# A change to a kernel

A Trainium2 kernel in Tile. Each change is traced through the code before it is run; then its result is given, and at the end why.

## The inputs

From the reference program:

~~~python
kernel_name = 'mk_xattn_ffn_d2_seqx_r8_9b742b'
~~~

The reference program's inputs, by name, type and shape:

~~~text
x: float32 [128, 64, 128]
ctx_1024: float32 [128, 64, 128]
mask_SxS2_ik0: int32 [64, 64]
mask_Bx1x1xS2_if1: int32 [128, 1, 1, 64]
L0_xattn_Wq: float32 [128, 128]
L0_xattn_bq: float32 [128]
L0_xattn_Wk: float32 [128, 128]
L0_xattn_bk: float32 [128]
L0_xattn_Wv: float32 [128, 128]
L0_xattn_bv: float32 [128]
L0_xattn_Wo: float32 [128, 128]
L0_xattn_bo: float32 [128]
L0_ffn_Wr: float32 [8, 128]
L0_ffn_Wqkv: float32 [8, 128, 384]
L0_ffn_Wo: float32 [8, 128, 128]
L1_xattn_sa_wq: float32 [128, 128]
L1_xattn_sa_bq: float32 [128]
L1_xattn_sa_wk: float32 [128, 128]
L1_xattn_sa_bk: float32 [128]
L1_xattn_sa_wv: float32 [128, 128]
L1_xattn_sa_bv: float32 [128]
L1_xattn_sa_wo: float32 [128, 128]
L1_xattn_sa_bo: float32 [128]
L1_xattn_ca_wq: float32 [128, 128]
L1_xattn_ca_bq: float32 [128]
L1_xattn_ca_wk: float32 [128, 128]
L1_xattn_ca_bk: float32 [128]
L1_xattn_ca_wv: float32 [128, 128]
L1_xattn_ca_bv: float32 [128]
L1_xattn_ca_wo: float32 [128, 128]
L1_xattn_ca_bo: float32 [128]
L1_xattn_ff_w1: float32 [128, 512]
L1_xattn_ff_b1: float32 [512]
L1_xattn_ff_w2: float32 [512, 128]
L1_xattn_ff_b2: float32 [128]
L1_xattn_g1: float32 [128]
L1_xattn_b1: float32 [128]
L1_xattn_g2: float32 [128]
L1_xattn_b2: float32 [128]
L1_xattn_g3: float32 [128]
L1_xattn_b3: float32 [128]
L1_ffn_router_w: float32 [16, 128]
L1_ffn_bias: float32 [16]
L1_ffn_gate_w: float32 [16, 128, 128]
L1_ffn_up_w: float32 [16, 128, 128]
L1_ffn_down_w: float32 [16, 128, 128]
L1_ffn_sh_gate_w: float32 [128, 256]
L1_ffn_sh_up_w: float32 [128, 256]
L1_ffn_sh_down_w: float32 [256, 128]
~~~

## The kernel

This version passes the check below. Parts that the changes do not touch are left out, as marked.

~~~python
import math
from contextlib import ExitStack, contextmanager
import numpy as np
import concourse.bass as bass
import concourse.tile as tile
from concourse import mybir
from concourse.masks import make_identity
from concourse._compat import with_exitstack
F32 = mybir.dt.float32
I32 = mybir.dt.int32
AF = mybir.ActivationFunctionType
ALU = mybir.AluOpType
AX = mybir.AxisListType
PSUM = bass.MemoryType.PSUM
DRAM = bass.MemoryType.DRAM
P = 128
S = 64
NB = 8
CH = NB * S
T = CH // P
NH = 16
HD = P // NH
NP = NH // 2
NR = 4
E0 = 8
KT = 8
ROT = 64
E1 = 16
NG, TKG, TOPK = 4, 2, 4
EPG = E1 // NG
NEG = -1.0e30
HUGE = 3.0e38
VECS = [
    "L0_xattn_bq", "L0_xattn_bk", "L0_xattn_bv",
# ... lines 35 to 38 left out
ROWS = [
    "L0_xattn_bo", "L1_xattn_sa_bo", "L1_xattn_ca_bo", "L1_xattn_ff_b2",
    "L1_xattn_g1", "L1_xattn_b1", "L1_xattn_g2", "L1_xattn_b2", "L1_xattn_g3", "L1_xattn_b3",
]
MATS = [
    "L0_xattn_Wq", "L0_xattn_Wk", "L0_xattn_Wv", "L0_xattn_Wo",
    "L1_xattn_sa_wq", "L1_xattn_sa_wk", "L1_xattn_sa_wv", "L1_xattn_sa_wo",
    "L1_xattn_ca_wq", "L1_xattn_ca_wk", "L1_xattn_ca_wv", "L1_xattn_ca_wo",
]
C_M4, C_BM, C_RK, C_COS, C_SIN, C_TRI, C_END = 0, 4, 132, 134, 198, 262, 518
def rearranged(a, pattern, **sizes):
    sides = []
    for side in pattern.split("->"):
        groups, inside = [], False
        for w in side.replace("(", " ( ").replace(")", " ) ").split():
            if w in "()":
                inside = w == "("
                groups += [[]] if inside else []
            elif inside:
                groups[-1].append(w)
            else:
                groups.append([w])
        sides.append(groups)
    left, right = sides
    for g, n in zip(left, a.shape):
        known = math.prod(sizes[w] for w in g if w in sizes)
        sizes.update({w: n // known for w in g if w not in sizes})
    names = [w for g in left for w in g]
    a = a.reshape([sizes[w] for w in names]).transpose([names.index(w) for g in right for w in g])
    return a.reshape([math.prod(sizes[w] for w in g) for g in right])
class Banks:
    def __init__(self, pool, slots):
        self.tile, self.slots = pool.tile, slots
class Buf:
    def __init__(self, pool, shape, name, tag, slots, dtype, real=None, turn=None):
        self.name, self.turn, self.line = name, turn, False
        self.pool, self.shape, self.tag, self.slots, self.dtype, self.real = pool, shape, tag, slots, dtype, real
        self.writers, self.readers, self.left, self.free_at, self.slot = [], [], 0, 0.0, None
class View:
    def __init__(self, buf, shadow, steps=()):
        self.buf, self.shadow, self.steps = buf, shadow, steps
    def __getitem__(self, k):
        return View(self.buf, self.shadow[k], self.steps + (("__getitem__", (k,), {}),))
    def rearrange(self, pattern, **kw):
        return View(self.buf, rearranged(self.shadow, pattern, **kw), self.steps + (("rearrange", (pattern,), kw),))
    def unsqueeze(self, i):
        return View(self.buf, np.expand_dims(self.shadow, i), self.steps + (("unsqueeze", (i,), {}),))
    def to_broadcast(self, shape):
        return View(self.buf, np.broadcast_to(self.shadow, shape), self.steps + (("to_broadcast", (shape,), {}),))
    def place(self):
        v = self.buf.real
        for name, args, kw in self.steps:
            v = getattr(v, name)(*args, **kw)
        return v
def elements(v):
    shape = v.shadow.shape if isinstance(v, View) else v.shape
    return math.prod(shape[1:])
def large(v):
    if isinstance(v, View):
        return not isinstance(v.buf.pool, Banks) and elements(v) > 1
    return hasattr(v, "shape") and elements(v) > 1
class Op:
    def __init__(self, n, engine, chunk):
        self.n, self.engine, self.chunk = n, engine, chunk
        self.calls, self.us, self.late, self.mode = [], 0.0, 0.1, None
        self.deps, self.then, self.waits, self.ready, self.start, self.end = set(), [], 0, 0.0, 0.0, 0.0
        self.bufs, self.news, self.line_up, self.done = [], [], [], False
class Plan:
    def __init__(self, tc, window, prompt=(), pace=0):
        self.prompt, self.pace = prompt, pace
        self.tc, self.nc, self.window = tc, tc.nc, window
        self.ops, self.chunk, self.group = [], 0, None
        self.tags, self.turns = {}, {}
        nc = tc.nc
        self.V, self.A, self.G, self.T, self.Y = (
            Recorder(self, e, n) for e, n in ((nc.vector, "V"), (nc.scalar, "A"), (nc.gpsimd, "G"), (nc.tensor, "T"), (nc.sync, "Y"))
        )
    def new(self, pool, shape, name, slots=None, dtype=F32, tag=None, in_turn=False):
        tag = name if tag is None else tag
        slots = pool.slots[tag] if isinstance(pool, Banks) else slots
        turn = None
        if in_turn:
            turn = self.turns.setdefault(tag, [0, 0])
            turn[0] += 1
            turn = (turn, turn[0])
        return View(Buf(pool, shape, name, tag, slots, dtype, turn=turn), np.broadcast_to(np.int8(0), shape))
    def held(self, tile):
        return View(Buf(None, list(tile.shape), None, None, 0, None, tile), np.broadcast_to(np.int8(0), list(tile.shape)))
    @contextmanager
    def one(self, us=None, line_up=()):
        self.group = []
        yield
        calls, self.group = self.group, None
        op = self._add(calls, us)
        op.line_up = [v.buf for v in line_up]
        for b in op.line_up:
            b.line = True
    def record(self, engine, eng, method, args, kw):
        call = (engine, eng, method, args, kw)
        if self.group is not None:
            self.group.append(call)
        else:
            self._add([call], None)
# ... lines 142 to 148 left out
        for engine, _, method, args, kw in calls:
# ... lines 150 to 180 left out
    def free_slots(self, b):
        return self.tags.setdefault((id(b.pool), b.tag), [0.0] * b.slots)
    def leaves(self, op, b):
        return all(
            all(d.done or b in d.bufs for d in x.deps) and all(min(self.free_slots(n)) < math.inf for n in x.news)
            for x in op.then if b in x.bufs
        )
    def run(self):
# ... lines 189 to 265 left out
        for op in order:
            for b in op.news:
                b.real = b.pool.tile(b.shape, b.dtype, name=b.name, tag=f"{b.tag}.{b.slot}", bufs=1)
# ... lines 269 to 274 left out
class Recorder:
    def __init__(self, plan, eng, name):
        self.plan, self.eng, self.name = plan, eng, name
    def __getattr__(self, method):
        return lambda *args, **kw: self.plan.record(self.name, self.eng, method, args, kw)
def duration(engine, method, out, args, kw):
    n = elements(out)
    if engine == "T":
# ... lines 283 to 286 left out
        one = max(0.00084 * n, 0.00087 * max(m, 64))
# ... lines 288 to 291 left out
    ins = [v for v in (*args[1:], *kw.values()) if hasattr(v, "shape") or isinstance(v, View)]
    n = max([n, *map(elements, ins)])
    if engine == "A":
        scaled = hasattr(kw.get("scale"), "shape") or isinstance(kw.get("scale"), View)
        return (0.35 if scaled else 0.06) + n * 0.00083, 0.2, None
    if engine == "V":
        return 0.06 + n / 960 + (0.12 if method == "tensor_scalar" and len(ins) == 3 and n > P else 0.0), 0.15, None
    if kw.get("op") == ALU.pow or ALU.pow in args:
        return 1.0, 0.1, None
    whole = [v for v in ins if isinstance(v, View) and not any(k[0] == "to_broadcast" for k in v.steps)]
    return 0.1 + n * (0.0023 if len(whole) > 1 and min(map(elements, whole)) == n else 0.0019), 0.1, None
@with_exitstack
def two_layers(ctx: ExitStack, tc: tile.TileContext, a: dict, out: bass.AP):
    nc = tc.nc
    n_seq = a["x"].shape[0]
    NCH = n_seq // NB
    const = ctx.enter_context(tc.tile_pool(name="const", bufs=1))
    kept = ctx.enter_context(tc.tile_pool(name="kept", bufs=1, space=DRAM))
    ident = const.tile([P, P], F32, name="ident")
    make_identity(nc, ident)
    cst = const.tile([P, C_END], F32, name="cst")
    nc.sync.dma_start(out=cst, in_=a["consts"])
    vec = const.tile([P, len(VECS) + 4], F32, name="vec")
    nc.sync.dma_start(out=vec, in_=a["vecs"])
    col = {n: vec[:, i : i + 1] for i, n in enumerate(VECS)}
    ff_b1 = [vec[:, len(VECS) + i : len(VECS) + i + 1] for i in range(4)]
    mats = const.tile([P, len(MATS), P], F32, name="mats")
    nc.scalar.dma_start(out=mats, in_=a["mats"].rearrange("m i o -> i m o"))
    mat = {n: mats[:, i, :] for i, n in enumerate(MATS)}
    rows_t = const.tile([P, len(ROWS), P], F32, name="rows_t")
    nc.scalar.dma_start(out=rows_t, in_=a["rows"].unsqueeze(0).to_broadcast([P, len(ROWS), P]))
    row = {n: rows_t[:, i, :] for i, n in enumerate(ROWS)}
    over_t = lambda r: r.unsqueeze(1).to_broadcast([P, T, P])
    ones = const.tile([P, S], F32, name="ones")
    nc.vector.memset(ones, 1.0)
    powers = const.tile([P, 4], F32, name="powers")
    for i, v in enumerate((-0.5, 0.5, 1.0e-5, -1.0)):
        nc.vector.memset(powers[:, i : i + 1], v)
    x_mid = [kept.tile([P, T, P], F32, name=f"xm{c}", tag=f"xm{c}") for c in range(NCH)]
    c_mid = [kept.tile([P, CH], F32, name=f"cm{c}", tag=f"cm{c}") for c in range(NCH)]
    def normed(pl, src, sb, affine=False, role="", n=3):
        V, A, G = pl.V, pl.A, pl.G
        st = pl.new(sb, [P, T, 6], "ln_st", 2, tag="ln_st" + role)
        mv = pl.new(sb, [P, T, 2], "ln_mv", 2, tag="ln_mv" + role)
        for t in range(T):
            V.bn_stats(st[:, t], src[:, t])
        for t in range(T):
            V.bn_aggr(mv[:, t], st[:, t])
        rs = pl.new(sb, [P, T], "ln_rs", 2, tag="ln_rs" + role)
        same = lambda i: powers[:, i : i + 1].to_broadcast([P, T])
        if affine:
            G.tensor_tensor(rs, mv[:, :, 1], same(1), ALU.pow)
            G.tensor_tensor(rs, rs, same(2), ALU.add)
            V.reciprocal(rs, rs)
        else:
            G.tensor_tensor(rs, mv[:, :, 1], same(2), ALU.add)
            G.tensor_tensor(rs, rs, same(0), ALU.pow)
        off = pl.new(sb, [P, T], "ln_off", 2, tag="ln_off" + role)
        G.tensor_tensor(off, mv[:, :, 0], rs, ALU.mult)
        G.tensor_tensor(off, off, same(3), ALU.mult)
        z = pl.new(sb, [P, T, P], "z", n, tag="z" + role)
        for t in range(T):
            A.activation(z[:, t], src[:, t], AF.Identity, bias=off[:, t : t + 1], scale=rs[:, t : t + 1])
        return z
    def turned(pl, src, sb, ps, tag, gamma=None, beta=None, dst=None, role="", n=2):
        p = pl.new(ps, [P, CH], "tr_ps", tag=tag)
        with pl.one():
            for t in range(T):
                pl.T.transpose(p[:, t * P : (t + 1) * P], src[:, t], ident)
        if dst is None:
            dst = pl.new(sb, [P, CH], "zT", n, tag="zT" + role)
        if gamma is None:
            pl.A.copy(dst, p)
        else:
            pl.V.tensor_scalar(dst, p, gamma, beta, ALU.mult, ALU.add)
        return dst
    V1 = HD + 1
    class Attention:
        def __init__(self, pl, pool, ps, n_v, n_kx, s, t, o="o"):
            one = pool("at1")
            self.pl, self.sb, self.ps, self.n_kx, self.s, self.t, self.o = pl, pool("at2"), ps, n_kx, s, t, o
            v_bd = [one.tile([P, NB, NP, 2 * V1], F32, name=f"v_bd{i}", tag=f"v_bd{i}") for i in range(n_v)]
# ... lines 374 to 379 left out
            for w in ("L0_xattn_", "L1_xattn_sa_", "L1_xattn_ca_"):
                self.bk[w] = one.tile([P, NR], F32, name=f"bk{len(self.bk)}", tag=f"bk{len(self.bk)}")
                nc.vector.tensor_scalar(self.bk[w], cst[:, C_M4 : C_M4 + NR], col[w + "bk"], None, ALU.mult)
            self.n = 0
        def run(self, c, zT, kvT, w, resid, dst, mask=None, role=""):
# ... lines 385 to 388 left out
            V, A, G, T_ = pl.V, pl.A, pl.G, pl.T
# ... lines 390 to 475 left out
    def biases(m, raw):
        nc.vector.tensor_copy(m, raw)
        nc.vector.tensor_scalar(m, m, 0.0, NEG, ALU.is_equal, ALU.mult)
    def query_key_mask(pool, src):
        raw = pool.tile([P, S], I32, name="qk_raw")
        for j in range(2):
            nc.sync.dma_start(out=raw[j * S : (j + 1) * S], in_=src)
        m = pool.tile([P, S], F32, name="qk_m")
        biases(m, raw)
        return lambda t: m.unsqueeze(1).unsqueeze(1).to_broadcast([P, 2, NR, S])
    def key_mask(pl, sb, c, src):
        raw = pl.new(sb, [P, T, S], "k_raw", 1, dtype=I32)
        two = src[c * NB : (c + 1) * NB].rearrange("(t j) k -> j t k", j=2)
        for j in range(2):
            pl.Y.dma_start(out=raw[j * S : (j + 1) * S], in_=two[j].unsqueeze(0).to_broadcast([S, T, S]))
        m = pl.new(sb, [P, T, S], "k_m", 2, in_turn=True)
        pl.V.tensor_copy(m, raw)
        pl.V.tensor_scalar(m, m, 0.0, NEG, ALU.is_equal, ALU.mult)
        return lambda t: m[:, t : t + 2].unsqueeze(2).to_broadcast([P, 2, NR, S])
    def routed_attention(x):
        NS = 2 * NB
        with ExitStack() as st:
            pool = lambda name, bufs=1, **kw: st.enter_context(tc.tile_pool(name=name, bufs=bufs, **kw))
            one, sb = pool("ra1"), pool("ra2")
            ps = banks(pool, a=4, b=4)
            pl = Plan(tc, 3)
            V, A, G, T_ = pl.V, pl.A, pl.G, pl.T
            wqkv = one.tile([P, E0, 3 * P], F32, name="wqkv")
            nc.sync.dma_start(out=wqkv, in_=a["L0_ffn_Wqkv"].rearrange("e i j -> i e j"))
            wo = one.tile([P, E0, P], F32, name="ra_wo")
            nc.scalar.dma_start(out=wo, in_=a["L0_ffn_Wo"].rearrange("e j i -> j e i"))
            wr = one.tile([P, 2 * P - E0], F32, name="wr")
            nc.vector.memset(wr, 0.0)
            nc.sync.dma_start(out=wr[:, P - E0 : P], in_=a["L0_ffn_WrT"])
            spread = one.tile([P, P, KT], F32, name="spread")
            nc.vector.tensor_copy(spread, ident.unsqueeze(2).to_broadcast([P, P, KT]))
            def route(g):
                z = [normed(pl, xs[2 * g + i], sb) for i in range(2)]
                zT = [turned(pl, t, sb, ps, "b") for t in z]
                psl = pl.new(ps, [P, S], "psl", tag="b")
                with pl.one():
                    for j in range(NS):
                        T_.matmul(
                            psl, lhsT=wr[:, P - E0 - E0 * j : 2 * P - E0 - E0 * j],
                            rhs=zT[j // NB][:, (j % NB) * S : (j % NB + 1) * S], start=j == 0, stop=j == NS - 1,
                        )
                rows = pl.new(sb, [P, 2, S], "rows", 2)
                sig = rows[:, 1, :]
                A.activation(sig, psl, AF.Sigmoid)
                top = pl.new(sb, [P, KT], "top", 1)
                V.max(out=top, in_=sig)
                left = pl.new(sb, [P, S], "left", 1)
                V.match_replace(out=left, in_to_replace=top, in_values=sig, imm_value=-1.0)
                taken = pl.new(sb, [P, S], "taken", 1)
                V.tensor_scalar(taken, left, 0.0, None, ALU.is_lt)
                cum = pl.new(sb, [P, S], "cum", 1)
                V.tensor_tensor_scan(cum, ones[:, :S], taken, 0.0, ALU.mult, ALU.add)
                V.tensor_tensor(rows[:, 0, :], cum, taken, ALU.mult)
                return z, rows
            def slots(t):
                return t.rearrange("p (e b r) -> p b e r", e=E0, b=NB)
            def natural(t):
                return t.rearrange("p (b e r) -> p b e r", e=E0, b=NB)
            xs = [pl.held(t) for t in x]
            na = lambda shape, name: pl.new(ps, shape, name, tag="a")
            nb = lambda shape, name: pl.new(ps, shape, name, tag="b")
            ns = lambda shape, name, n=2: pl.new(sb, shape, name, n)
            for c in range(NCH):
                pl.chunk = c
                if c % 2 == 0:
                    zs, rows = route(c // 2)
                z = zs[c % 2]
                psr = na([P, 4, 2, S], "psr")
                with pl.one():
                    for t in range(4):
                        at = (c % 2) * S + 16 * t
                        T_.matmul(
                            psr[:, t].rearrange("p u s -> p (u s)"),
                            lhsT=spread[:, at : at + 16, :].rearrange("p a r -> p (a r)"),
                            rhs=rows.rearrange("p u s -> p (u s)"), start=True, stop=True,
                        )
                hot = ns([P, 4, 2, S], "hot")
                for b2 in range(2):
                    V.tensor_scalar(
                        hot[:, :, b2, :], psr[:, :, 0, :], cst[:, C_RK + b2 : C_RK + b2 + 1], None, ALU.is_equal
                    )
                gated = ns([P, 4, 2, S], "gated")
                for b2 in range(2):
                    V.tensor_tensor(gated[:, :, b2, :], hot[:, :, b2, :], psr[:, :, 1, :], ALU.mult)
                psh = na([P, 4, P], "psh")
                with pl.one():
                    for t in range(4):
                        T_.transpose(psh[:, t], hot[:, t].rearrange("p u s -> p (u s)"), ident)
                hotT = ns([P, 4, P], "hotT")
                A.copy(hotT, psh)
                psg = na([P, CH], "psg")
                with pl.one():
                    for t in range(4):
                        T_.matmul(psg[:, t * P : (t + 1) * P], lhsT=z[:, t], rhs=hotT[:, t], start=True, stop=True)
                xg = ns([P, CH], "xg")
                V.tensor_copy(slots(xg), natural(psg))
                trig = []
                for name, at in (("cosg", C_COS), ("sing", C_SIN)):
                    pc = na([ROT, CH], f"ps_{name}")
                    T_.matmul(pc, lhsT=cst[:, at : at + ROT], rhs=hotT.rearrange("p t s -> p (t s)"), start=True, stop=True)
                    t = ns([ROT, CH], name)
                    V.tensor_copy(slots(t), natural(pc))
                    trig.append(t)
                rot = []
                for u in range(3):
                    p3 = na([P, CH], f"ps3{u}")
                    with pl.one():
                        for e in range(E0):
                            T_.matmul(
                                p3[:, e * S : (e + 1) * S], lhsT=wqkv[:, e, u * P : (u + 1) * P],
                                rhs=xg[:, e * S : (e + 1) * S], start=True, stop=True,
                            )
                    r = ns([P, CH], f"rot{u}")
                    if u == 2:
                        A.copy(r, p3)
                    else:
                        sw = ns([ROT, CH], f"sw{u}")
                        A.copy(sw[0 : ROT // 2], p3[ROT // 2 : ROT])
                        A.copy(sw[ROT // 2 : ROT], p3[0 : ROT // 2])
                        A.copy(r[ROT:P], p3[ROT:P])
                        V.tensor_tensor(r[0:ROT], trig[0], p3[0:ROT], ALU.mult)
                        G.tensor_tensor(sw, sw, trig[1], ALU.mult)
                        V.tensor_tensor(r[0:ROT], r[0:ROT], sw, ALU.add)
                    rot.append(r)
                pss, psv = nb([P, 4, P], "ra_pss"), nb([P, 4, P], "ra_psv")
                with pl.one():
                    for t in range(4):
                        cut = slice(t * P, (t + 1) * P)
                        T_.matmul(pss[:, t], lhsT=rot[0][:, cut], rhs=rot[1][:, cut], start=True, stop=True)
                with pl.one():
                    for t in range(4):
                        T_.transpose(psv[:, t], rot[2][:, t * P : (t + 1) * P], ident)
                v = ns([P, 4, P], "ra_v")
                A.copy(v, psv)
                sc = ns([P, 4, P], "sc")
                V.scalar_tensor_tensor(
                    sc, pss, 1.0 / math.sqrt(P), cst[:, C_BM : C_BM + P].unsqueeze(1).to_broadcast([P, 4, P]), ALU.mult, ALU.add
                )
                mx = ns([P, 4], "ra_mx")
                V.tensor_reduce(mx, sc, AX.X, ALU.max)
                G.tensor_tensor(sc, sc, mx.unsqueeze(2).to_broadcast([P, 4, P]), ALU.subtract)
                A.activation(sc, sc, AF.Exp)
                su = ns([P, 4], "ra_su")
                V.tensor_reduce(su, sc, AX.X, ALU.add)
                V.reciprocal(su, su)
                G.tensor_tensor(sc, sc, su.unsqueeze(2).to_broadcast([P, 4, P]), ALU.mult)
# ... lines 627 to 643 left out
                V.tensor_copy(natural(xp), slots(psp))
                psy = nb([P, 4, P], "psy")
                with pl.one():
                    for t in range(4):
                        T_.transpose(psy[:, t], xp[:, t * P : (t + 1) * P], ident)
                y = ns([P, 4, P], "y")
                A.copy(y, psy)
                psz = nb([P, T, P], "psz")
                with pl.one():
                    for t in range(4):
                        T_.matmul(
                            psz[:, t], lhsT=gated[:, t].rearrange("p u s -> p (u s)"), rhs=y[:, t], start=True, stop=True
                        )
                V.tensor_tensor(xs[c], xs[c], psz, ALU.add)
                pl.Y.dma_start(out=pl.held(x_mid[c]), in_=xs[c])
            pl.run()
    def second_layer():
        with ExitStack() as st:
            pool = lambda name, bufs=1, **kw: st.enter_context(tc.tile_pool(name=name, bufs=bufs, **kw))
            one, sb, dram = pool("la1"), pool("la2"), pool("la_d", space=DRAM)
            ps = banks(pool, a=4, m=3, y=1)
            pl = Plan(tc, 5, prompt="m", pace=25)
            decoder = decoder_block(pl, pool, one, sb, ps)
            experts = expert_layer(pl, one, sb, dram, ps)
            for c in range(NCH):
                pl.chunk = c
                x = pl.new(sb, [P, T, P], "x", 5)
                pl.Y.dma_start(out=x, in_=pl.held(x_mid[c]))
                cT = pl.new(sb, [P, CH], "cT", 3)
                pl.Y.dma_start(out=cT, in_=pl.held(c_mid[c]))
                decoder(c, x, cT)
                experts(c, x)
            pl.run()
    def decoder_block(pl, pool, one, sb, ps):
        w1 = one.tile([P, 4, P], F32, name="w1")
        nc.sync.dma_start(out=w1, in_=a["L1_xattn_ff_w1"].rearrange("i (f o) -> i f o", f=4))
        w2 = one.tile([P, 4, P], F32, name="w2")
        nc.scalar.dma_start(out=w2, in_=a["L1_xattn_ff_w2"].rearrange("(f i) o -> i f o", f=4))
        shift = one.tile([P, 2, P], F32, name="shift")
        nc.vector.tensor_tensor(shift[:, 0], row["L1_xattn_b1"], row["L1_xattn_ca_bo"], ALU.add)
        nc.vector.tensor_tensor(shift[:, 1], row["L1_xattn_b2"], row["L1_xattn_ff_b2"], ALU.add)
        qk = query_key_mask(one, a["mask_SxS2_ik0"])
        attend = Attention(pl, pool, ps, 2, 1, ("a",) * NR, "m", "a")
        def moved(zn, gamma, shift, role):
            r = pl.new(sb, [P, T, P], "r", 1, tag="r" + role)
            pl.G.tensor_tensor(r, zn, over_t(gamma), ALU.mult)
            pl.G.tensor_tensor(r, r, over_t(shift), ALU.add)
            return r
        def run(c, x, cT):
            z = normed(pl, x, sb, role="0", n=1)
            zT = turned(pl, z, sb, ps, "m", role="0", n=1)
            r = pl.new(sb, [P, T, P], "r", 2, tag="r0")
            pl.G.tensor_tensor(r, z, over_t(row["L1_xattn_sa_bo"]), ALU.add)
            attend.run(c, zT, zT, "L1_xattn_sa_", r, r, qk, "0")
            z = normed(pl, r, sb, affine=True, role="1", n=1)
            zT = turned(pl, z, sb, ps, "m", col["L1_xattn_g1"], col["L1_xattn_b1"], role="1", n=1)
            r = moved(z, row["L1_xattn_g1"], shift[:, 0], "1")
            km = key_mask(pl, sb, c, a["mask_Bx1x1xS2_if1"])
            attend.run(c, zT, cT, "L1_xattn_ca_", r, r, km, "1")
            z = normed(pl, r, sb, affine=True, role="2", n=1)
            zT = turned(pl, z, sb, ps, "m", col["L1_xattn_g2"], col["L1_xattn_b2"], role="2", n=1)
            r = moved(z, row["L1_xattn_g2"], shift[:, 1], "2")
            h = []
            for f in range(4):
                ph = pl.new(ps, [P, CH], "ph", tag="m")
                pl.T.matmul(ph, lhsT=w1[:, f], rhs=zT, start=True, stop=True)
                h.append(pl.new(sb, [P, CH], "h", 1, tag=f"h{f}"))
                pl.A.activation(h[f], ph, AF.Relu, bias=ff_b1[f])
            po = pl.new(ps, [P, T, P], "po", tag="m")
            with pl.one():
                for t in range(T):
                    for f in range(4):
                        pl.T.matmul(po[:, t], lhsT=h[f][:, t * P : (t + 1) * P], rhs=w2[:, f], start=f == 0, stop=f == 3)
            pl.V.tensor_tensor(r, r, po, ALU.add)
            r = moved(normed(pl, r, sb, affine=True, role="3", n=1), row["L1_xattn_g3"], row["L1_xattn_b3"], "3")
            pl.G.tensor_tensor(x, x, r, ALU.add)
        return run
    def expert_layer(pl, one, sb, dram, ps):
        wg = one.tile([P, E1 + 2, P], F32, name="wg")
        wu = one.tile([P, E1 + 2, P], F32, name="wu")
        wd = one.tile([P, E1 + 2, P], F32, name="wd")
# ... lines 725 to 730 left out
        rw = one.tile([P, E1], F32, name="rw")
        nc.sync.dma_start(out=rw, in_=a["L1_ffn_router_wT"])
        bias = one.tile([P, E1], F32, name="r_bias")
        nc.sync.dma_start(out=bias, in_=a["L1_ffn_bias"].unsqueeze(0).to_broadcast([P, E1]))
        tri = cst[:, C_TRI : C_TRI + E1 * E1].rearrange("p (i j) -> p i j", i=E1)
        V, A, G, T_ = pl.V, pl.A, pl.G, pl.T
        def rank(v, n, name):
            dims = [P, T, n, n]
            other, own = v.unsqueeze(2).to_broadcast(dims), v.unsqueeze(3).to_broadcast(dims)
            gt = pl.new(sb, dims, f"{name}_gt", 2)
            eq = pl.new(sb, dims, f"{name}_eq", 2)
            V.tensor_tensor(gt, other, own, ALU.is_gt)
            V.tensor_tensor(eq, other, own, ALU.is_equal)
            G.tensor_tensor(eq, eq, tri[:, :n, :n].unsqueeze(1).to_broadcast(dims), ALU.mult)
            V.tensor_tensor(gt, gt, eq, ALU.add)
            r = pl.new(sb, [P, T, n], f"{name}_r", 2)
            V.tensor_reduce(r, gt, AX.X, ALU.add)
            return r
        def route(z):
            psl = pl.new(ps, [P, T, E1], "r_psl", tag="m")
            with pl.one():
# ... lines 752 to 811 left out
        def run(c, x):
            zT = turned(pl, normed(pl, x, sb, role="4", n=1), sb, ps, "m", role="4")
            all_w = route(zT)
            py = pl.new(ps, [P, CH], "y")
            for e in range(E1 + 2):
                ph = pl.new(ps, [P, CH], "gate", tag="m")
                T_.matmul(ph, lhsT=wg[:, e], rhs=zT, start=True, stop=True)
                pu = pl.new(ps, [P, CH], "up", tag="m")
                T_.matmul(pu, lhsT=wu[:, e], rhs=zT, start=True, stop=True)
                g = pl.new(sb, [P, CH], "mo_g", 3, in_turn=True)
                A.activation(g, ph, AF.Silu)
                if e < E1:
                    G.tensor_tensor(g, g, all_w[e], ALU.mult)
                act = pl.new(sb, [P, CH], "mo_a", 3, in_turn=True)
                V.tensor_tensor(act, g, pu, ALU.mult)
                T_.matmul(py, lhsT=wd[:, e], rhs=act, start=e == 0, stop=e == E1 + 1)
            yT = pl.new(sb, [P, CH], "yT", 1)
            A.copy(yT, py)
            pt = pl.new(ps, [P, T, P], "pt", tag="m")
            with pl.one():
                for t in range(T):
                    T_.transpose(pt[:, t], yT[:, t * P : (t + 1) * P], ident)
            V.tensor_tensor(x, x, pt, ALU.add)
            pl.Y.dma_start(out=pl.held(tokens(out, c)), in_=x)
        return run
    def banks(pool, **slots):
        ps = pool("banks", space=PSUM)
        return Banks(ps, slots)
    def tokens(t, c):
        return t[c * NB : (c + 1) * NB].rearrange("(t u) s d -> (u s) t d", u=2)
    def cross_attention(x):
        with ExitStack() as st:
            pool = lambda name, bufs=1, **kw: st.enter_context(tc.tile_pool(name=name, bufs=bufs, **kw))
            sb = pool("xa2")
            ps = banks(pool, s0=1, s1=1, s2=1, s3=1, t=2, o=1, m=1)
            pl = Plan(tc, 4, prompt="m", pace=6)
            attend = Attention(pl, pool, ps, 3, 3, ("s0", "s1", "s2", "s3"), "t")
            xs = [pl.held(t) for t in x]
            for c in range(NCH):
                pl.chunk = c
                pl.Y.dma_start(out=xs[c], in_=tokens(a["x"], c))
                t = pl.new(sb, [P, T, P], "ld", 3)
                pl.Y.dma_start(out=t, in_=tokens(a["ctx_1024"], c))
                cT = pl.new(sb, [P, CH], "cT", 4)
                turned(pl, t, None, ps, "m", dst=cT)
                pl.Y.dma_start(out=pl.held(c_mid[c]), in_=cT)
                zT = turned(pl, normed(pl, xs[c], sb), sb, ps, "m")
                pl.G.tensor_tensor(xs[c], xs[c], over_t(row["L0_xattn_bo"]), ALU.add)
                attend.run(c, zT, cT, "L0_xattn_", xs[c], xs[c])
            pl.run()
    with tc.tile_pool(name="stream", bufs=1) as stream:
        x = [stream.tile([P, T, P], F32, name=f"x{c}", tag=f"x{c}") for c in range(NCH)]
        cross_attention(x)
        routed_attention(x)
    second_layer()
def _constants():
    import numpy as np
    c = np.zeros((P, C_END), np.float32)
    p = np.arange(P)
    c[p, C_M4 + p // HD % NR] = 1.0
    same = p[:, None] // KT == p[None, :] // KT
    c[:, C_BM : C_BM + P] = np.where(same & (p[:, None] >= p[None, :]), 0.0, -1.0e30)
    for b2 in range(2):
        c[:, C_RK + b2] = np.where(p // S == b2, p % KT + 1, -1)
    half = ROT // 2
    inv = (1.0 / np.float32(10000.0) ** (np.arange(half, dtype=np.float32) * np.float32(2.0) / np.float32(ROT))).astype(np.float32)
    ang = (p % S).astype(np.float32)[:, None] * inv[None, :]
    c[:, C_COS : C_COS + ROT] = np.tile(np.cos(ang), 2)
    c[:, C_SIN : C_SIN + ROT] = np.concatenate([-np.sin(ang), np.sin(ang)], 1)
    i = np.arange(E1)
    c[:, C_TRI:] = (i[None, :] < i[:, None]).astype(np.float32).reshape(-1)
    return c
def kernel(**inputs):
    import numpy as np
    import concourse.bacc as bacc
    from concourse.bass_utils import run_bass_kernel_spmd
    g = {n: np.asarray(v) for n, v in inputs.items()}
    n_seq = g["x"].shape[0]
    arrays = {
        "consts": _constants(),
        "vecs": np.stack([g[n] for n in VECS] + list(g["L1_xattn_ff_b1"].reshape(4, P)), 1),
        "rows": np.stack([g[n] for n in ROWS]),
        "mats": np.stack([g[n].T if n.startswith("L0") else g[n] for n in MATS]),
        "L0_ffn_WrT": g["L0_ffn_Wr"].T,
        "L1_ffn_router_wT": g["L1_ffn_router_w"].T,
        "mask_Bx1x1xS2_if1": g["mask_Bx1x1xS2_if1"].reshape(n_seq, S),
    }
    for n in (
        "x", "ctx_1024", "mask_SxS2_ik0", "L0_ffn_Wqkv", "L0_ffn_Wo", "L1_xattn_ff_w1", "L1_xattn_ff_w2",
        "L1_ffn_bias", "L1_ffn_gate_w", "L1_ffn_up_w", "L1_ffn_down_w", "L1_ffn_sh_gate_w", "L1_ffn_sh_up_w", "L1_ffn_sh_down_w",
    ):
        arrays[n] = g[n]
    arrays = {f"in_{n}": np.ascontiguousarray(v) for n, v in arrays.items()}
    nc = bacc.Bacc("TRN2", target_bir_lowering=False, num_devices=1)
    aps = {
        n[3:]: nc.dram_tensor(n, v.shape, mybir.dt.from_np(v.dtype), kind="ExternalInput").ap() for n, v in arrays.items()
    }
    out = nc.dram_tensor("out_0", (n_seq, S, P), F32, kind="ExternalOutput").ap()
    with tile.TileContext(nc) as tc:
        two_layers(tc, aps, out)
    r = run_bass_kernel_spmd(nc, [arrays], core_ids=[0])
    return r.results[0]["out_0"]
~~~

## The check

Each version is built for the chip and then run in the instruction-level simulator with its race detector on. The run must end, and the outputs must be finite and agree with the reference within bounds. A version can fail by a data race, a semaphore race, a deadlock, NaN or inf, wrong values, a read of memory that it has not written, or a refusal by the build. The simulator fills memory that was never written with NaN and refuses most reads of bytes that still belong to an earlier tile. Tile gives a tile its slot at its first write; tiles of one tag take their slots in the order in which the code first writes them, while other ready work may be reordered; a deadlock over slots is found when the kernel is built.

## Change 1, to the kernel above

~~~diff
--- before.py
+++ after.py
@@ -28,6 +28,7 @@
 E1 = 16
 NG, TKG, TOPK = 4, 2, 4
 EPG = E1 // NG
+PACE1 = 25
 NEG = -1.0e30
 HUGE = 3.0e38
 VECS = [
@@ -45,7 +46,7 @@
     "L1_xattn_sa_wq", "L1_xattn_sa_wk", "L1_xattn_sa_wv", "L1_xattn_sa_wo",
     "L1_xattn_ca_wq", "L1_xattn_ca_wk", "L1_xattn_ca_wv", "L1_xattn_ca_wo",
 ]
-C_M4, C_BM, C_RK, C_COS, C_SIN, C_TRI, C_END = 0, 4, 132, 134, 198, 262, 518
+C_M4, C_BM, C_RK, C_COS, C_SIN, C_TRI, C_R8, C_END = 0, 4, 132, 134, 198, 262, 518, 526
 def rearranged(a, pattern, **sizes):
     sides = []
     for side in pattern.split("->"):
@@ -303,8 +304,7 @@
 @with_exitstack
 def two_layers(ctx: ExitStack, tc: tile.TileContext, a: dict, out: bass.AP):
     nc = tc.nc
-    n_seq = a["x"].shape[0]
-    NCH = n_seq // NB
+    NCH = a["x"].shape[0]
     const = ctx.enter_context(tc.tile_pool(name="const", bufs=1))
     kept = ctx.enter_context(tc.tile_pool(name="kept", bufs=1, space=DRAM))
     ident = const.tile([P, P], F32, name="ident")
@@ -328,7 +328,6 @@
     for i, v in enumerate((-0.5, 0.5, 1.0e-5, -1.0)):
         nc.vector.memset(powers[:, i : i + 1], v)
     x_mid = [kept.tile([P, T, P], F32, name=f"xm{c}", tag=f"xm{c}") for c in range(NCH)]
-    c_mid = [kept.tile([P, CH], F32, name=f"cm{c}", tag=f"cm{c}") for c in range(NCH)]
     def normed(pl, src, sb, affine=False, role="", n=3):
         V, A, G = pl.V, pl.A, pl.G
         st = pl.new(sb, [P, T, 6], "ln_st", 2, tag="ln_st" + role)
@@ -492,68 +491,85 @@
         pl.V.tensor_copy(m, raw)
         pl.V.tensor_scalar(m, m, 0.0, NEG, ALU.is_equal, ALU.mult)
         return lambda t: m[:, t : t + 2].unsqueeze(2).to_broadcast([P, 2, NR, S])
-    def routed_attention(x):
-        NS = 2 * NB
+    def first_layer():
         with ExitStack() as st:
             pool = lambda name, bufs=1, **kw: st.enter_context(tc.tile_pool(name=name, bufs=bufs, **kw))
-            one, sb = pool("ra1"), pool("ra2")
-            ps = banks(pool, a=4, b=4)
-            pl = Plan(tc, 3)
-            V, A, G, T_ = pl.V, pl.A, pl.G, pl.T
-            wqkv = one.tile([P, E0, 3 * P], F32, name="wqkv")
-            nc.sync.dma_start(out=wqkv, in_=a["L0_ffn_Wqkv"].rearrange("e i j -> i e j"))
-            wo = one.tile([P, E0, P], F32, name="ra_wo")
-            nc.scalar.dma_start(out=wo, in_=a["L0_ffn_Wo"].rearrange("e j i -> j e i"))
-            wr = one.tile([P, 2 * P - E0], F32, name="wr")
-            nc.vector.memset(wr, 0.0)
-            nc.sync.dma_start(out=wr[:, P - E0 : P], in_=a["L0_ffn_WrT"])
-            spread = one.tile([P, P, KT], F32, name="spread")
-            nc.vector.tensor_copy(spread, ident.unsqueeze(2).to_broadcast([P, P, KT]))
-            def route(g):
-                z = [normed(pl, xs[2 * g + i], sb) for i in range(2)]
-                zT = [turned(pl, t, sb, ps, "b") for t in z]
-                psl = pl.new(ps, [P, S], "psl", tag="b")
-                with pl.one():
-                    for j in range(NS):
-                        T_.matmul(
-                            psl, lhsT=wr[:, P - E0 - E0 * j : 2 * P - E0 - E0 * j],
-                            rhs=zT[j // NB][:, (j % NB) * S : (j % NB + 1) * S], start=j == 0, stop=j == NS - 1,
-                        )
-                rows = pl.new(sb, [P, 2, S], "rows", 2)
-                sig = rows[:, 1, :]
-                A.activation(sig, psl, AF.Sigmoid)
-                top = pl.new(sb, [P, KT], "top", 1)
-                V.max(out=top, in_=sig)
-                left = pl.new(sb, [P, S], "left", 1)
-                V.match_replace(out=left, in_to_replace=top, in_values=sig, imm_value=-1.0)
-                taken = pl.new(sb, [P, S], "taken", 1)
-                V.tensor_scalar(taken, left, 0.0, None, ALU.is_lt)
-                cum = pl.new(sb, [P, S], "cum", 1)
-                V.tensor_tensor_scan(cum, ones[:, :S], taken, 0.0, ALU.mult, ALU.add)
-                V.tensor_tensor(rows[:, 0, :], cum, taken, ALU.mult)
-                return z, rows
-            def slots(t):
-                return t.rearrange("p (e b r) -> p b e r", e=E0, b=NB)
-            def natural(t):
-                return t.rearrange("p (b e r) -> p b e r", e=E0, b=NB)
-            xs = [pl.held(t) for t in x]
-            na = lambda shape, name: pl.new(ps, shape, name, tag="a")
-            nb = lambda shape, name: pl.new(ps, shape, name, tag="b")
-            ns = lambda shape, name, n=2: pl.new(sb, shape, name, n)
+            one, sb = pool("fl1"), pool("fl2")
+            ps = banks(pool, a=4, m=4)
+            pl = Plan(tc, 4, prompt="m", pace=PACE1)
+            attend = Attention(pl, pool, ps, 2, 2, ("a",) * NR, "m", "a")
+            routed = routed_attention(pl, one, sb, ps, pool("fl_d", space=DRAM))
+            xs = []
             for c in range(NCH):
                 pl.chunk = c
-                if c % 2 == 0:
-                    zs, rows = route(c // 2)
-                z = zs[c % 2]
-                psr = na([P, 4, 2, S], "psr")
-                with pl.one():
-                    for t in range(4):
-                        at = (c % 2) * S + 16 * t
-                        T_.matmul(
-                            psr[:, t].rearrange("p u s -> p (u s)"),
-                            lhsT=spread[:, at : at + 16, :].rearrange("p a r -> p (a r)"),
-                            rhs=rows.rearrange("p u s -> p (u s)"), start=True, stop=True,
-                        )
+                xs.append(pl.new(sb, [P, T, P], "x", 6))
+                pl.Y.dma_start(out=xs[c], in_=a["x"][c])
+                cT = pl.new(sb, [P, CH], "cT", 3)
+                pl.Y.dma_start(out=cT, in_=a["ctxT"][c])
+                zT = turned(pl, normed(pl, xs[c], sb, n=2), sb, ps, "m")
+                pl.G.tensor_tensor(xs[c], xs[c], over_t(row["L0_xattn_bo"]), ALU.add)
+                attend.run(c, zT, cT, "L0_xattn_", xs[c], xs[c])
+                if c % 2:
+                    routed(c - 1, xs[c - 1 :])
+            pl.run()
+    def routed_attention(pl, one, sb, ps, dram):
+        NS = 2 * NB
+        V, A, G, T_ = pl.V, pl.A, pl.G, pl.T
+        wqkv = one.tile([P, E0, 3 * P], F32, name="wqkv")
+        nc.sync.dma_start(out=wqkv, in_=a["L0_ffn_Wqkv"].rearrange("e i j -> i e j"))
+        wo = one.tile([P, E0, P], F32, name="ra_wo")
+        nc.scalar.dma_start(out=wo, in_=a["L0_ffn_Wo"].rearrange("e j i -> j e i"))
+        wr = one.tile([P, 2 * P - E0], F32, name="wr")
+        nc.vector.memset(wr, 0.0)
+        nc.sync.dma_start(out=wr[:, P - E0 : P], in_=a["L0_ffn_WrT"])
+        hotTs = [one.tile([P, 4, 2, E0, KT], F32, name=f"hotT{i}") for i in range(2)]
+        for t in hotTs:
+            nc.gpsimd.memset(t, 0.0)
+        hotTs = [pl.held(t) for t in hotTs]
+        def route(xs):
+            z = [normed(pl, x, sb, role="r", n=3) for x in xs]
+            zT = [turned(pl, t, sb, ps, "m", role="r") for t in z]
+            psl = pl.new(ps, [P, S], "psl", tag="m")
+            with pl.one():
+                for j in range(NS):
+                    T_.matmul(
+                        psl, lhsT=wr[:, P - E0 - E0 * j : 2 * P - E0 - E0 * j],
+                        rhs=zT[j // NB][:, (j % NB) * S : (j % NB + 1) * S], start=j == 0, stop=j == NS - 1,
+                    )
+            rows = pl.new(sb, [P, 2, S], "rows", 2)
+            sig = rows[:, 1, :]
+            A.activation(sig, psl, AF.Sigmoid)
+            top = pl.new(sb, [P, KT], "top", 1)
+            V.max(out=top, in_=sig)
+            left = pl.new(sb, [P, S], "left", 1)
+            V.match_replace(out=left, in_to_replace=top, in_values=sig, imm_value=-1.0)
+            taken = pl.new(sb, [P, S], "taken", 1)
+            V.tensor_scalar(taken, left, 0.0, None, ALU.is_lt)
+            cum = pl.new(sb, [P, S], "cum", 1)
+            V.tensor_tensor_scan(cum, ones[:, :S], taken, 0.0, ALU.mult, ALU.add)
+            V.tensor_tensor(rows[:, 0, :], cum, taken, ALU.mult)
+            flat = pl.new(dram, [P, 2 * S], "rows_d", 2)
+            pl.Y.dma_start(out=flat, in_=rows.rearrange("p u s -> p (u s)"))
+            psT = pl.new(ps, [S, P], "rankT_ps", tag="m")
+            T_.transpose(psT, rows[:, 0, :], ident)
+            rankT = pl.new(sb, [P, NB, E0], "rankT", 2)
+            for b2 in range(2):
+                A.copy(rankT[b2 * S : (b2 + 1) * S], psT.rearrange("s (t u e) -> u s t e", u=2, e=E0)[b2])
+            return z, flat, rankT
+        def slots(t):
+            return t.rearrange("p (e b r) -> p b e r", e=E0, b=NB)
+        def natural(t):
+            return t.rearrange("p (b e r) -> p b e r", e=E0, b=NB)
+        na = lambda shape, name: pl.new(ps, shape, name, tag="m")
+        nb = lambda shape, name: pl.new(ps, shape, name, tag="m")
+        ns = lambda shape, name, n=2: pl.new(sb, shape, name, n)
+        def run(c, xs):
+            zs, flat, rankT = route(xs)
+            for i, (x, z) in enumerate(zip(xs, zs)):
+                psr = ns([P, 4, 2, S], "psr")
+                of = flat[i * S : (i + 1) * S].rearrange("(t a) (u s) -> a t u s", t=4, u=2)
+                for r in range(KT):
+                    pl.Y.dma_start(out=psr[r:P:KT], in_=of)
                 hot = ns([P, 4, 2, S], "hot")
                 for b2 in range(2):
                     V.tensor_scalar(
@@ -562,27 +578,27 @@
                 gated = ns([P, 4, 2, S], "gated")
                 for b2 in range(2):
                     V.tensor_tensor(gated[:, :, b2, :], hot[:, :, b2, :], psr[:, :, 1, :], ALU.mult)
-                psh = na([P, 4, P], "psh")
-                with pl.one():
-                    for t in range(4):
-                        T_.transpose(psh[:, t], hot[:, t].rearrange("p u s -> p (u s)"), ident)
-                hotT = ns([P, 4, P], "hotT")
-                A.copy(hotT, psh)
+                hotT = hotTs[i]
+                for b2 in range(2):
+                    half = slice(b2 * S, (b2 + 1) * S)
+                    dims = [S, 4, E0, KT]
+                    V.tensor_tensor(
+                        hotT[half, :, b2], rankT[half, 4 * i : 4 * i + 4].unsqueeze(3).to_broadcast(dims),
+                        cst[half, C_R8 : C_R8 + KT].unsqueeze(1).unsqueeze(1).to_broadcast(dims), ALU.is_equal,
+                    )
                 psg = na([P, CH], "psg")
                 with pl.one():
                     for t in range(4):
-                        T_.matmul(psg[:, t * P : (t + 1) * P], lhsT=z[:, t], rhs=hotT[:, t], start=True, stop=True)
+                        T_.matmul(psg[:, t * P : (t + 1) * P], lhsT=z[:, t], rhs=hotT[:, t].rearrange("p u e r -> p (u e r)"), start=True, stop=True)
                 xg = ns([P, CH], "xg")
                 V.tensor_copy(slots(xg), natural(psg))
-                trig = []
-                for name, at in (("cosg", C_COS), ("sing", C_SIN)):
-                    pc = na([ROT, CH], f"ps_{name}")
-                    T_.matmul(pc, lhsT=cst[:, at : at + ROT], rhs=hotT.rearrange("p t s -> p (t s)"), start=True, stop=True)
-                    t = ns([ROT, CH], name)
-                    V.tensor_copy(slots(t), natural(pc))
-                    trig.append(t)
+                pc = na([P, CH], "ps_trig")
+                T_.matmul(pc, lhsT=cst[:, C_COS : C_COS + 2 * ROT], rhs=hotT.rearrange("p t u e r -> p (t u e r)"), start=True, stop=True)
+                trig = ns([P, CH], "trig")
+                V.tensor_copy(slots(trig), natural(pc))
+                pl.Y.dma_start(out=pl.held(x_mid[i]).rearrange("p t f -> p (t f)"), in_=trig)
                 rot = []
-                for u in range(3):
+                for u in range(2):
                     p3 = na([P, CH], f"ps3{u}")
                     with pl.one():
                         for e in range(E0):
@@ -591,16 +607,13 @@
                                 rhs=xg[:, e * S : (e + 1) * S], start=True, stop=True,
                             )
                     r = ns([P, CH], f"rot{u}")
-                    if u == 2:
-                        A.copy(r, p3)
-                    else:
-                        sw = ns([ROT, CH], f"sw{u}")
-                        A.copy(sw[0 : ROT // 2], p3[ROT // 2 : ROT])
-                        A.copy(sw[ROT // 2 : ROT], p3[0 : ROT // 2])
-                        A.copy(r[ROT:P], p3[ROT:P])
-                        V.tensor_tensor(r[0:ROT], trig[0], p3[0:ROT], ALU.mult)
-                        G.tensor_tensor(sw, sw, trig[1], ALU.mult)
-                        V.tensor_tensor(r[0:ROT], r[0:ROT], sw, ALU.add)
+                    sw = ns([P, CH], f"sw{u}")
+                    A.copy(sw[ROT : ROT + ROT // 2], p3[ROT // 2 : ROT])
+                    A.copy(sw[ROT + ROT // 2 : 2 * ROT], p3[0 : ROT // 2])
+                    A.copy(r[ROT:P], p3[ROT:P])
+                    V.tensor_tensor(r[0:ROT], trig[0:ROT], p3[0:ROT], ALU.mult)
+                    G.tensor_tensor(sw[0:ROT], sw[ROT:P], trig[ROT:P], ALU.mult)
+                    V.tensor_tensor(r[0:ROT], r[0:ROT], sw[0:ROT], ALU.add)
                     rot.append(r)
                 pss, psv = nb([P, 4, P], "ra_pss"), nb([P, 4, P], "ra_psv")
                 with pl.one():
@@ -608,8 +621,11 @@
                         cut = slice(t * P, (t + 1) * P)
                         T_.matmul(pss[:, t], lhsT=rot[0][:, cut], rhs=rot[1][:, cut], start=True, stop=True)
                 with pl.one():
-                    for t in range(4):
-                        T_.transpose(psv[:, t], rot[2][:, t * P : (t + 1) * P], ident)
+                    for e in range(E0):
+                        T_.matmul(
+                            psv[e % 2 * S : (e % 2 + 1) * S, e // 2], lhsT=xg[:, e * S : (e + 1) * S],
+                            rhs=wqkv[:, e, 2 * P :], start=True, stop=True,
+                        )
                 v = ns([P, 4, P], "ra_v")
                 A.copy(v, psv)
                 sc = ns([P, 4, P], "sc")
@@ -654,9 +670,9 @@
                         T_.matmul(
                             psz[:, t], lhsT=gated[:, t].rearrange("p u s -> p (u s)"), rhs=y[:, t], start=True, stop=True
                         )
-                V.tensor_tensor(xs[c], xs[c], psz, ALU.add)
-                pl.Y.dma_start(out=pl.held(x_mid[c]), in_=xs[c])
-            pl.run()
+                V.tensor_tensor(x, x, psz, ALU.add)
+                pl.Y.dma_start(out=pl.held(x_mid[c]), in_=x)
+        return run
     def second_layer():
         with ExitStack() as st:
             pool = lambda name, bufs=1, **kw: st.enter_context(tc.tile_pool(name=name, bufs=bufs, **kw))
@@ -670,7 +686,7 @@
                 x = pl.new(sb, [P, T, P], "x", 5)
                 pl.Y.dma_start(out=x, in_=pl.held(x_mid[c]))
                 cT = pl.new(sb, [P, CH], "cT", 3)
-                pl.Y.dma_start(out=cT, in_=pl.held(c_mid[c]))
+                pl.Y.dma_start(out=cT, in_=a["ctxT"][c])
                 decoder(c, x, cT)
                 experts(c, x)
             pl.run()
@@ -832,37 +848,12 @@
                 for t in range(T):
                     T_.transpose(pt[:, t], yT[:, t * P : (t + 1) * P], ident)
             V.tensor_tensor(x, x, pt, ALU.add)
-            pl.Y.dma_start(out=pl.held(tokens(out, c)), in_=x)
+            pl.Y.dma_start(out=pl.held(out[c]), in_=x)
         return run
     def banks(pool, **slots):
         ps = pool("banks", space=PSUM)
         return Banks(ps, slots)
-    def tokens(t, c):
-        return t[c * NB : (c + 1) * NB].rearrange("(t u) s d -> (u s) t d", u=2)
-    def cross_attention(x):
-        with ExitStack() as st:
-            pool = lambda name, bufs=1, **kw: st.enter_context(tc.tile_pool(name=name, bufs=bufs, **kw))
-            sb = pool("xa2")
-            ps = banks(pool, s0=1, s1=1, s2=1, s3=1, t=2, o=1, m=1)
-            pl = Plan(tc, 4, prompt="m", pace=6)
-            attend = Attention(pl, pool, ps, 3, 3, ("s0", "s1", "s2", "s3"), "t")
-            xs = [pl.held(t) for t in x]
-            for c in range(NCH):
-                pl.chunk = c
-                pl.Y.dma_start(out=xs[c], in_=tokens(a["x"], c))
-                t = pl.new(sb, [P, T, P], "ld", 3)
-                pl.Y.dma_start(out=t, in_=tokens(a["ctx_1024"], c))
-                cT = pl.new(sb, [P, CH], "cT", 4)
-                turned(pl, t, None, ps, "m", dst=cT)
-                pl.Y.dma_start(out=pl.held(c_mid[c]), in_=cT)
-                zT = turned(pl, normed(pl, xs[c], sb), sb, ps, "m")
-                pl.G.tensor_tensor(xs[c], xs[c], over_t(row["L0_xattn_bo"]), ALU.add)
-                attend.run(c, zT, cT, "L0_xattn_", xs[c], xs[c])
-            pl.run()
-    with tc.tile_pool(name="stream", bufs=1) as stream:
-        x = [stream.tile([P, T, P], F32, name=f"x{c}", tag=f"x{c}") for c in range(NCH)]
-        cross_attention(x)
-        routed_attention(x)
+    first_layer()
     second_layer()
 def _constants():
     import numpy as np
@@ -879,7 +870,8 @@
     c[:, C_COS : C_COS + ROT] = np.tile(np.cos(ang), 2)
     c[:, C_SIN : C_SIN + ROT] = np.concatenate([-np.sin(ang), np.sin(ang)], 1)
     i = np.arange(E1)
-    c[:, C_TRI:] = (i[None, :] < i[:, None]).astype(np.float32).reshape(-1)
+    c[:, C_R8:] = np.arange(1, KT + 1)
+    c[:, C_TRI:C_R8] = (i[None, :] < i[:, None]).astype(np.float32).reshape(-1)
     return c
 def kernel(**inputs):
     import numpy as np
@@ -887,6 +879,8 @@
     from concourse.bass_utils import run_bass_kernel_spmd
     g = {n: np.asarray(v) for n, v in inputs.items()}
     n_seq = g["x"].shape[0]
+    def in_tiles(t):
+        return t.reshape(n_seq // NB, T, P, P).transpose(0, 2, 1, 3)
     arrays = {
         "consts": _constants(),
         "vecs": np.stack([g[n] for n in VECS] + list(g["L1_xattn_ff_b1"].reshape(4, P)), 1),
@@ -894,10 +888,12 @@
         "mats": np.stack([g[n].T if n.startswith("L0") else g[n] for n in MATS]),
         "L0_ffn_WrT": g["L0_ffn_Wr"].T,
         "L1_ffn_router_wT": g["L1_ffn_router_w"].T,
+        "x": in_tiles(g["x"]),
+        "ctxT": g["ctx_1024"].reshape(n_seq // NB, CH, P).transpose(0, 2, 1),
         "mask_Bx1x1xS2_if1": g["mask_Bx1x1xS2_if1"].reshape(n_seq, S),
     }
     for n in (
-        "x", "ctx_1024", "mask_SxS2_ik0", "L0_ffn_Wqkv", "L0_ffn_Wo", "L1_xattn_ff_w1", "L1_xattn_ff_w2",
+        "mask_SxS2_ik0", "L0_ffn_Wqkv", "L0_ffn_Wo", "L1_xattn_ff_w1", "L1_xattn_ff_w2",
         "L1_ffn_bias", "L1_ffn_gate_w", "L1_ffn_up_w", "L1_ffn_down_w", "L1_ffn_sh_gate_w", "L1_ffn_sh_up_w", "L1_ffn_sh_down_w",
     ):
         arrays[n] = g[n]
@@ -906,8 +902,8 @@
     aps = {
         n[3:]: nc.dram_tensor(n, v.shape, mybir.dt.from_np(v.dtype), kind="ExternalInput").ap() for n, v in arrays.items()
     }
-    out = nc.dram_tensor("out_0", (n_seq, S, P), F32, kind="ExternalOutput").ap()
+    out = nc.dram_tensor("out_0", (n_seq // NB, P, T, P), F32, kind="ExternalOutput").ap()
     with tile.TileContext(nc) as tc:
         two_layers(tc, aps, out)
     r = run_bass_kernel_spmd(nc, [arrays], core_ids=[0])
-    return r.results[0]["out_0"]
+    return r.results[0]["out_0"].transpose(0, 2, 1, 3).reshape(n_seq, S, P)
~~~

### Trace

**Step 1. The hunks, in order.**
- `PACE1` is new; `C_R8` and `C_END = 526` add eight columns to `cst`.
- `NCH` becomes `a["x"].shape[0]`, and `c_mid` goes. `x_mid` stays: one DRAM tile per chunk.
- `cross_attention` and the old `routed_attention` become `first_layer` plus a recorder `routed_attention(...)` that returns `run(c, xs)`. PSUM tags are `a=4, m=4`. `x` has 6 slots.
- `route` now also writes `flat` (DRAM, 2 slots) and `rankT` (SBUF, 2 slots).
- `psr` moves from PSUM to SBUF and is filled by eight DMAs. `hotT` becomes two persistent tiles. One `trig` tile replaces two.
- A new DMA writes `trig` to `x_mid[i]`.
- `rot` covers two values of `u`; `psv` comes straight from matmuls. `sw` is `[P, CH]`.
- The closing add and store use `x` and `x_mid[c]`.
- `second_layer` loads `a["ctxT"][c]`. The output and input layouts are prepared on the host.

**Step 2. Constants.** Does the new column block collide? `C_TRI = 262` and `C_R8 = 518` leave 256 columns = 16·16, so `c[:, C_TRI:C_R8]` takes the 256 values. `c[:, C_R8:]` is 8 wide and receives `np.arange(1, 9)`. No overlap.

**Step 3. Layouts on the host.** `in_tiles` reshapes to `(chunk, T, P, P)` and transposes to `(chunk, P, T, P)`. The old `tokens` gave partition `(u s)` with u = 2 and free `t d`; token t·128 + u·64 + s agrees. `ctxT` is `(chunk, P, CH)`, as the transposes made it. `NCH` from the new `x` shape equals `n_seq // NB`. The return value undoes the layout. These agree.

**Step 4. Router order.** `psl` row is 8j + e for sequence j of 16. `psT` is its transpose, `[64, 128]`, and `"s (t u e) -> u s t e"` with u=2, e=8 gives t = 8. So `rankT[u*64+s, t, e]` holds sequence 2t+u. For i=0 the slice is 0:4, for i=1 it is 4:8: sequences 0..7 and 8..15. Correct.

**Step 5. `psr` by DMA.** `flat[i*64:(i+1)*64]` as `(t a)(u s)` with t=4 gives a=16. For r=0 the destination is partitions 0, 8, ..., 120; for r=7 it is 7, 15, ..., 127. Together all 128 partitions are written. Row 16t + a lands on partitions 8a + r, as the old `spread` matmul placed it. The partition step sits in dim 0, which is the form the Trainium skill allows. `flat` is written by a `pl.Y` DMA and is a Plan and Tile tile, so the readers follow it.

**Step 6. `hotT`.** Both tiles are zeroed by `nc.gpsimd.memset`. The two halves write `[0:64, :, 0]` and `[64:128, :, 1]`; the off-diagonal blocks stay zero. Each half's inputs `rankT` and `cst` both start at 0 or both at 64, so no pair of SBUF inputs differs in quadrant. Ranks are 1..8 against columns 1..8, and an untaken 0 matches none. Held once before the loop, so one `Buf` per tile carries the reuse between pairs.

**Step 7. Trig and rotation.** `C_COS : C_COS + 128` spans 134..262, cos then sin. Output partitions 0..63 are cos and 64..127 are sin. `sw[64:96]` takes `p3[32:64]`, and `sw[96:128]` takes `p3[0:32]`. The GpSimd product reads `sw[ROT:P]` and `trig[ROT:P]`, both from partition 64, and writes `sw[0:ROT]`. Whether GpSimd may shift partitions like this the Trainium skill does not say directly; nothing is rested on it.

**Step 8. `psv`.** For e=0 the output is partitions 0..63 of block 0; e=1 is partitions 64..127 of block 0; e=7 is 64..127 of block 3. Token e·64 + k lands at partition (e%2)·64 + k of block e//2, the same place the transposes used. No group accumulates, so `start=True` in a shared bank loses nothing.

**Step 9. What goes into `x_mid`?** The old store was `out=pl.held(x_mid[c]), in_=xs[c]` with c the chunk. Now `run(c, xs)` receives the pair's base: `routed(c - 1, xs[c - 1 :])` is called for odd loop values.
- First trip, loop c=1: `run(0, [x0, x1])`. At i=0 the end writes `x_mid[0]` from x0. At i=1 the end again says `x_mid[c]` with c=0, from x1.
- Next, loop c=3: `run(2, [x2, x3])`. Both x2 and x3 go to `x_mid[2]`.
- Last: both chunks of the pair go to `x_mid[NCH-2]`.

Does anything rebind `c` inside the loop? The printed body binds `i`, `x`, `z`, `r`, `b2`, `u`, `t`, `e`, `half` and `cut`; lines 627 to 643 are left out, untouched by the diff, and previously relied on `c` as the outer loop index. The finding stands on the printed lines: odd chunks have no store of their own.

**Step 10. The other writer of `x_mid`.** `pl.Y.dma_start(out=pl.held(x_mid[i]).rearrange("p t f -> p (t f)"), in_=trig)` writes cos and sin values to `x_mid[0]` (i=0) and `x_mid[1]` (i=1) on every pair. Nothing in the first layer reads them back, and `trig` is already in SBUF. So chunk 1's residual stream in DRAM is trig data, and `x_mid[0]` is rewritten by later pairs too. Each `pl.held` is a new `Buf`, so the Plan need not keep these writes in order among themselves. Tile still tracks the real tile and orders the accesses as emitted, so this is a wrong content, not a race.

**Step 11. The reader.** `second_layer` runs c over all of `range(NCH)` with `pl.Y.dma_start(out=x, in_=pl.held(x_mid[c]))`. For c=0 and c=1 it finds finite but wrong data. For c=3, 5, ... no printed instruction ever wrote `x_mid[3]`, `x_mid[5]`, and so on. That load reads DRAM never written; the simulator's fill would be NaN.

Does c=3 exist? `NCH` is `n_seq // NB`, here 128 // 8 = 16, so it does. The slot counts (`x` 6 here, 5 in the second layer; windows 4 and 5) are tuned for more than two chunks. With `NCH = 2` the result would be finite and wrong instead.

**Step 12. Removed waits and space.** The removed `c_mid` stores and loads are replaced by input loads, with no producer to wait for. The SBUF total cannot be formed, since Attention's tiles are partly left out. PSUM counts 4 + 4 = 8 banks.

**Step 13. Weighing.** The fault of steps 9 to 11 is certain on every schedule. With at least four chunks, the first symptom is a load of `x_mid[3]`, which nothing wrote; with exactly two chunks it would be wrong values. NaN downstream or a builder refusal is the same fault under another name. The remaining hunks agree with the old layout. The forecast is a read of unwritten memory.

Verdict before the run: it reads memory that it has not written, or goes out of bounds (chance of passing: 3 in 100).

### Result

The version produced NaN or inf.

~~~text
NonfiniteError: xm3_83 has 65536 nan elements, 100%
~~~

## Trying a fix

Steps 9 to 11 found it. `xm3_83` is `x_mid[3]`, and its 65536 NaN are all 128·4·128 elements: the store at `x_mid[c]` never adds `i`. The repair must give every chunk its own store and drop the `trig` store, which overwrites `x_mid[0]` and `x_mid[1]`.

~~~diff
--- before.py
+++ after.py
@@ -597,5 +597,4 @@
                 trig = ns([P, CH], "trig")
                 V.tensor_copy(slots(trig), natural(pc))
-                pl.Y.dma_start(out=pl.held(x_mid[i]).rearrange("p t f -> p (t f)"), in_=trig)
                 rot = []
                 for u in range(2):
@@ -672,5 +671,5 @@
                         )
                 V.tensor_tensor(x, x, psz, ALU.add)
-                pl.Y.dma_start(out=pl.held(x_mid[c]), in_=x)
+                pl.Y.dma_start(out=pl.held(x_mid[c + i]), in_=x)
         return run
     def second_layer():
~~~

With base `c` even and `i` 0 or 1, `c + i` names each chunk once, so every `x_mid` tile gets exactly one store, from its own finished `x`. The `trig` tile stays in SBUF and keeps its readers. The left-out lines 627 to 643 could rebind `i`, though that is unlikely. The recorded plan loses one DMA per chunk, which may shift its order but adds no slot. A second fault in numbers that the NaN hid remains the main risk. Chance of passing: 88 in 100.

The patched version passed the check.

The run confirms that the two edits together give finite outputs that agree with the reference; the patched version was not run on a chip. They cure the fault, add no order and give up only the `trig` store, which no printed first-layer line reads back. Neither edit ran alone. That left-out lines 627 to 643 keep `i` was assumed. The pair call could instead pass each chunk's tile alongside `x`.

## Why change 1 failed

The deciding rule comes from the code and the check's stated fill: each tile that the next layer loads must last have been written with its own chunk's result. Before the change the closing store was safe because `c` was the chunk itself, and no other printed line wrote `x_mid`.

A chip would be harmed too: an odd chunk's result goes to the even chunk's tile and never to its own, whatever the unwritten DRAM holds.

The trace in hindsight. The forecast was right about the failure and its fault, though the check filed it as NaN or inf and not as a read of unwritten memory. Steps 9 and 11 decided it before the message did, and they hold.

Step 9's remark that lines 627 to 643 "previously relied on `c`" rests on left-out lines and is a guess. The GpSimd product that step 7 doubted, with its output at another start partition than its inputs, passes in the simulator in the patched version, which settles nothing about the chip.

The result agrees with step 11: chunk 3 exists, and the chunks come in pairs, so `NCH` is at least 4. The `trig` store of step 10 is absent from the patched version. With the index alone repaired, later pairs would still aim cos and sin at the first two chunks' tiles; that was not run.

To carry over. When a loop body moves into a function that handles several chunks, recheck every use of the old chunk index, above all the stores, by listing which tile each trip writes and which tiles the next layer reads. Check too whether a leftover store, here `trig` into `x_mid[i]`, fills a missing tile with finite wrong data.
